# A change to a kernel

A Trainium2 kernel in Tile for eight cores. Each change is traced through the code before it is run; then its result is given, and at the end why.

## The inputs

From the reference program:

~~~python
kernel_name = 'mk_adaln_d1_jaxref_r8_9bf67d'
~~~

The reference program's inputs, by name, type and shape, before any split over the cores:

~~~text
L0_attn_x: bfloat16 [4, 256, 256]
L0_attn_Wq: bfloat16 [256, 256]
L0_attn_bq: bfloat16 [256]
L0_attn_Wk: bfloat16 [256, 256]
L0_attn_bk: bfloat16 [256]
L0_attn_Wv: bfloat16 [256, 256]
L0_attn_bv: bfloat16 [256]
L0_attn_Wo: bfloat16 [256, 256]
L0_attn_bo: bfloat16 [256]
L0_ffn_gate_kernel: bfloat16 [256, 8]
L0_ffn_w0_kernel: bfloat16 [8, 256, 512]
L0_ffn_w1_kernel: bfloat16 [8, 256, 512]
L0_ffn_wo_kernel: bfloat16 [8, 512, 256]
L0_c: bfloat16 [4, 256]
L0_wmod: bfloat16 [256, 1536]
~~~

## The kernel

This version passes the check below.

~~~python
import concourse.bass as bass
from concourse import mybir
from concourse.libnrt import (
    PhysicalAddress,
    get_dma_mask_from_physical,
    logical_to_physical_core_id,
)
AF = mybir.ActivationFunctionType
ALU = mybir.AluOpType
AX = mybir.AxisListType
ET = mybir.EngineType
BF = mybir.dt.bfloat16
F32 = mybir.dt.float32
N_EXPERTS = 8
BANK = 2048
def input_shard_spec():
    batch = ("core_a", "core_b")
    return {"L0_attn_x": (batch, None, None), "L0_c": (batch, None)}
def kernel(tc, ins, outs):
    nc = tc.nc
    with (
        tc.sbuf_pool(name="sb", bufs=1) as sb,
        tc.psum_pool(name="ps", bufs=1) as ps,
        nc.allow_non_contiguous_dma(reason="bias and condition columns"),
        nc.allow_low_precision(reason="bf16 operands"),
    ):
        every = sb.tile([128, 8, 256], BF, name="every")
        with tc.manual_schedule(engines={ET.PE, ET.DVE, ET.Activation, ET.SP, ET.Pool}):
            mine, spid = compute(tc, nc, sb, ps, ins, outs)
        gather(tc, nc, every, mine, spid, outs[0])
def gather(tc, nc, every, mine, spid, out):
    with tc.collective(replica_groups=[list(range(8))], shared_outs=[every[:]], sems=1) as cc:
        (recv,) = cc.sems
        for arm in tc.SwitchCoreId([ET.Pool], n=256):
            rank = arm.logical % 8
            me = int(arm) % 128
            core = lambda r: logical_to_physical_core_id(arm.logical - rank + r, arm.node_id_4, trn_type="TRN2")
            if rank == 0:
                cc.wait_entry_barrier(synchronizes=[])
                total = sum(bin(get_dma_mask_from_physical(core(r), me)).count("1") for r in range(1, 8))
                cc.wait_inc(recv, total, acquire=[every[:]])
            else:
                pa = PhysicalAddress.from_phys(core(0))
                cc.remote_dma(
                    every[:, rank, :], mine[:], remote_sem=recv, pid=pa.pnc, routing_id=pa.rid,
                    dma_engine_mask=get_dma_mask_from_physical(me, core(0)),
                )
    o_view = out.rearrange("b (h p) d -> p (b h) d", p=128)
    nc.scalar.dma_start(out=o_view[:, 0, :], in_=mine[:])
    nc.sync.dma_start(out=o_view[:, 1:8, :], in_=every[:, 1:8, :], cond=spid == 0)
def rsqrt(dve, pool, out, var, tmp, mhalf):
    dve.tensor_scalar_add(tmp, var, 1e-5)
    pool.tensor_tensor(out, tmp, mhalf, op=ALU.pow)
def compute(tc, nc, sb, ps, ins, outs):
    pe, dve, act, pool = nc.tensor, nc.vector, nc.scalar, nc.gpsimd
    def bank(name, shape, b, dtype=F32):
        return ps.tile(shape, dtype, name=name, offset=b * BANK)
    def tile(name, shape, dtype=BF):
        return sb.tile(shape, dtype, name=name)
    x, c, wmod = ins["L0_attn_x"], ins["L0_c"], ins["L0_wmod"]
    x_sb = tile("x_sb", [128, 2, 256])
    nc.sync.dma_start(out=x_sb[:], in_=x[0].rearrange("(t p) d -> p t d", p=128))
    cT = tile("cT", [128, 2])
    act.dma_start(out=cT[:], in_=c[0].rearrange("(k p) -> p k", p=128))
    wm = tile("wm", [128, 2, 1536])
    wm_src = wmod.rearrange("(k p) n -> p k n", p=128)
    def load_mod(lo, hi):
        nc.sync.dma_start(out=wm[:, :, lo:hi], in_=wm_src[:, :, lo:hi])
    def load_w(name):
        t = tile("w" + name, [128, 2, 256])
        nc.sync.dma_start(out=t[:], in_=ins["L0_attn_W" + name].rearrange("(k p) n -> p k n", p=128))
        return t
    bpad = tile("bpad", [1, 2, 16, 32])
    brow = tile("brow", [1, 2, 256])
    def load_bpad(i, name):
        nc.sync.dma_start(out=bpad[:, i, :, 0:16], in_=ins["L0_attn_b" + name].rearrange("(h j) -> h j", j=16).unsqueeze(0))
    def load_b(i, name):
        nc.sync.dma_start(out=brow[:, i, :], in_=ins["L0_attn_b" + name][:].unsqueeze(0))
    warm = tile("warm", [128, 512])
    dve.memset(warm[:], 0.0)
    wq_pad = tile("wq_pad", [128, 2, 16, 32])
    wk_pad = tile("wk_pad", [128, 2, 16, 32])
    mpad = tile("mpad", [128, 4, 2, 4, 32])
    v_sb = tile("v_sb", [128, 2, 16, 17])
    one = tile("one", [1, 128])
    dve.memset(bpad[:, :, :, 16:32], 0.0)
    dve.memset(bpad[:, 1, :, 16:17], 1.0)
    dve.memset(one[:], 1.0)
    dve.memset(wk_pad[:], 0.0)
    dve.memset(wq_pad[:], 0.0)
    mhalf = tile("mhalf", [128, 2], F32)
    onef = tile("onef", [128, 1], F32)
    pool.memset(mhalf[:], -0.5)
    pool.memset(onef[:], 1.0)
    eps = tile("eps", [128, 1], F32)
    pool.memset(eps[:], 1e-5)
    ident = tile("ident", [128, 128])
    pool.memset(ident[:], 1.0)
    pool.affine_select(
        out=ident[:], in_=ident[:], compare_op=ALU.is_equal, fill=0.0, base=0,
        pattern=[[-1, 128]], channel_multiplier=1,
    )
    pool.memset(mpad[:], 0.0)
    pool.memset(v_sb[:, :, :, 16:17], 1.0)
    ppid = pe.partition_id()
    load_mod(0, 512)
    wk = load_w("k")
    wq = load_w("q")
    load_bpad(1, "k")
    load_bpad(0, "q")
    wv = load_w("v")
    load_mod(512, 1536)
    wo = load_w("o")
    load_b(0, "v")
    load_b(1, "o")
    gate = tile("gate", [128, 2, 8])
    nc.sync.dma_start(out=gate[:], in_=ins["L0_ffn_gate_kernel"].rearrange("(k p) n -> p k n", p=128))
    w0s, w1s, wos = ([tile(f"{n}_{e}", [128, k, m]) for e in range(N_EXPERTS)] for n, k, m in (("w0", 2, 512), ("w1", 2, 512), ("wo", 4, 256)))
    def load_e(n, t, e):
        nc.sync.dma_start(out=t[e][:], in_=ins[f"L0_ffn_{n}_kernel"][e].rearrange("(k p) n -> p k n", p=128))
    for e in range(N_EXPERTS):
        load_e("w0", w0s, e)
        load_e("w1", w1s, e)
        if e < 4:
            load_e("wo", wos, e)
        if e > 0 and e < 5:
            load_e("wo", wos, 3 + e)
    spid = nc.sync.partition_id()
    def warm_up(b, n, cols=512):
        w_ps = bank(f"warm_ps{b}", [128, 512], b)
        for _ in range(n):
            pe.matmul(w_ps[:, 0:cols], warm[:, 0:128], warm[:, 0:cols], start=True, stop=True)
    warm_up(7, 5)
    cth = tile("cth", [128, 2], F32)
    sc = tile("sc", [128, 2])
    act.activation(cth[:], cT[:], AF.Tanh, scale=0.5)
    st1 = tile("st1", [128, 2, 6], F32)
    mv1 = tile("mv1", [128, 2, 2], F32)
    ve1 = tile("ve1", [128, 2], F32)
    rs1 = tile("rs1", [128, 2], F32)
    dve.bn_stats(st1[:, 0, :], x_sb[:, 0, :])
    dve.bn_stats(st1[:, 1, :], x_sb[:, 1, :])
    dve.bn_aggr(mv1[:, 0, :], st1[:, 0, :])
    dve.bn_aggr(mv1[:, 1, :], st1[:, 1, :])
    dve.scalar_tensor_tensor(sc[:], cth[:], 1.0, cT[:], op0=ALU.add, op1=ALU.mult)
    rsqrt(dve, pool, rs1[:], mv1[:, :, 1], ve1[:], mhalf[:])
    xc = tile("xc", [128, 2, 256])
    dg = tile("dg", [128, 2, 128])
    dve.tensor_scalar(xc[:, 0, :], x_sb[:, 0, :], mv1[:, 0, 0:1], None, op0=ALU.subtract)
    dve.tensor_scalar(xc[:, 1, :], x_sb[:, 1, :], mv1[:, 1, 0:1], None, op0=ALU.subtract)
    for t in range(2):
        dve.tensor_scalar(dg[:, t, :], ident[:], rs1[:, t : t + 1], None, op0=ALU.mult)
    sc_bc = tile("sc_bc", [128, 2, 128])
    pool.tensor_copy(sc_bc[:], sc[:].unsqueeze(2).broadcast_to([128, 2, 128]))
    modT_ps = bank("modT_ps", [128, 8], 0)
    def mod_cols(dst, j0, j1):
        for j in range(j0, j1):
            for k in range(2):
                pe.matmul(dst[:, j - j0 : j - j0 + 1], wm[:, k, j * 128 : j * 128 + 128], sc[:, k : k + 1], start=k == 0, stop=k == 1)
    mod_cols(modT_ps, 0, 4)
    modT = tile("modT", [128, 8], F32)
    act.mul(modT[:, 0:2], modT_ps[:, 0:2], 0.5)
    act.activation(modT[:, 2:4], modT_ps[:, 2:4], AF.Identity, scale=0.5, bias=onef[:])
    dve.tensor_copy(wk_pad[:, :, :, 0:16], wk[:].rearrange("p k (h j) -> p k h j", j=16))
    dve.tensor_copy(wq_pad[:, :, :, 0:16], wq[:].rearrange("p k (h j) -> p k h j", j=16))
    warm_up(7, 1)
    warm_up(7, 1, 128)
    hT = tile("hT", [128, 2, 256])
    hT_ps = [bank(f"hT_ps{k}", [128, 256], 2 + k) for k in range(2)]
    for t in range(2):
        for k in (1, 0):
            pe.matmul(hT_ps[k][:, t * 128 : t * 128 + 128], xc[:, t, k * 128 : k * 128 + 128], dg[:, t, :], start=True, stop=True)
    act.activation(hT[:, 1, :], hT_ps[1][:], AF.Identity, scale=modT[:, 3:4], bias=modT[:, 1:2])
    dve.tensor_scalar(hT[:, 0, :], hT_ps[0][:], modT[:, 2:3], modT[:, 0:1], op0=ALU.mult, op1=ALU.add)
    own = bass.ds((ppid % 2) * 128, 128)
    q_ps = bank("q_ps", [128, 4, 128], 1)
    k_ps = [bank(f"k_ps{ch}", [128, 256], 4 + ch) for ch in range(4)]
    q_sb = tile("q_sb", [128, 4, 128])
    k_sb = tile("k_sb", [128, 4, 256])
    def head_cols(w, k, ch):
        return w[:, k, ch * 4 : ch * 4 + 4, :].rearrange("p h j -> p (h j)")
    def bias_row(b, ch):
        return bpad[:, b, ch * 4 : ch * 4 + 4, :].rearrange("o h j -> o (h j)")
    kb = tile("kb", [128, 4], F32)
    for ch in range(4):
        pe.matmul(modT_ps[:, 4 + ch : 5 + ch], bias_row(1, ch), one[:, 0:1], start=True, stop=True)
    dve.tensor_copy(kb[:], modT_ps[:, 4:8])
    pe.matmul(q_ps[:], warm[:, 0:128], warm[:], start=True, stop=False, skip_group_check=True)
    for ch in range(4):
        pe.matmul(q_ps[:, ch, :], bias_row(0, ch), one[:, 0:128], start=False, stop=False, skip_group_check=True)
    graw = tile("graw", [128, 2, 256], F32)
    gs = tile("gs", [128, 2, 256], F32)
    gt = tile("gt", [128, 2, 256], F32)
    g = tile("g", [128, 2, 256], F32)
    wo_ga = tile("wo_ga", [128, 2, 256])
    bo_ga = tile("bo_ga", [1, 256])
    def gate_cols(g_ps, j):
        for k in range(2):
            pe.matmul(g_ps, sc_bc[:, k, :], wm[:, k, j * 256 : j * 256 + 256], start=k == 0, stop=k == 1)
    def clamp(i, parts):
        if 0 in parts:
            pool.tensor_scalar(gs[:, i, :], graw[:, i, :], 0.0, 0.5, op0=ALU.is_ge, op1=ALU.subtract)
            pool.tensor_mul(gt[:, i, :], graw[:, i, :], gs[:, i, :])
        if 1 in parts:
            pool.tensor_scalar(gt[:, i, :], gt[:, i, :], 0.125, 4.0, op0=ALU.max, op1=ALU.mult)
        if 2 in parts:
            pool.tensor_mul(g[:, i, :], gt[:, i, :], gs[:, i, :])
    def q_proj(ch):
        for k in (1, 0):
            pe.matmul(q_ps[:, ch, :], head_cols(wq_pad, k, ch), hT[:, k, own], start=False, stop=k == 0, skip_group_check=True)
    def k_proj(ch):
        for k in (1, 0):
            pe.matmul(k_ps[ch][:], head_cols(wk_pad, k, ch), hT[:, k, :], start=k == 1, stop=k == 0)
    def k_copy(ch):
        if ch % 2 == 0:
            dve.tensor_scalar_add(k_sb[:, ch, :], k_ps[ch][:], kb[:, ch : ch + 1])
        else:
            act.activation(k_sb[:, ch, :], k_ps[ch][:], AF.Identity, bias=kb[:, ch : ch + 1])
    k_proj(0)
    k_proj(1)
    for ch in range(4):
        q_proj(ch)
    k_proj(2)
    k_proj(3)
    k_copy(0)
    k_copy(1)
    dve.tensor_copy(q_sb[:, 0:2, :], q_ps[:, 0:2, :])
    act.copy(q_sb[:, 2:4, :], q_ps[:, 2:4, :])
    k_copy(2)
    k_copy(3)
    s_ps = [bank(f"s_ps{i}", [128, 2, 2, 256], 2 * i) for i in range(4)]
    def scores(hf):
        for ch in range(4):
            for gr in (2, 3, 0, 1):
                r = slice(32 * gr, 32 * gr + 32)
                p = slice(64 * (ch % 2), 64 * (ch % 2) + 64)
                pe.matmul(
                    s_ps[2 * hf + gr // 2][p, gr % 2, ch // 2, :], q_sb[r, ch, 64 * hf : 64 * hf + 64], k_sb[r, ch, :],
                    start=True, stop=True,
                )
    scores(0)
    g_ps = bank("g_ps", [128, 2, 256], 4)
    gate_cols(g_ps[:, 0, :], 2)
    gate_cols(g_ps[:, 1, :], 5)
    act.mul(graw[:], g_ps[:], 0.5)
    clamp(0, (0,))
    v_ps = bank("v_ps", [128, 2, 256], 5)
    for t in range(2):
        for k in range(2):
            pe.matmul(v_ps[:, t, :], hT[:, k, t * 128 : t * 128 + 128], wv[:, k, :], start=k == 0, stop=k == 1)
    act.copy(v_sb[:, :, :, 0:16], v_ps[:].rearrange("p t (h j) -> p t h j", j=16))
    m2_ps = bank("m2_ps", [128, 6], 6)
    mod_cols(m2_ps[:, 0:4], 6, 10)
    for k in range(2):
        pe.matmul(m2_ps[:, 4 + k : 5 + k], brow[:, 0, k * 128 : k * 128 + 128], one[:, 0:1], start=True, stop=True)
    warm_up(7, 1)
    bvc = tile("bvc", [128, 2], F32)
    act.mul(modT[:, 4:6], m2_ps[:, 0:2], 0.5)
    act.activation(modT[:, 6:8], m2_ps[:, 2:4], AF.Identity, scale=0.5, bias=onef[:])
    act.copy(bvc[:], m2_ps[:, 4:6])
    rows = [slice(0, 64), slice(64, 128)]
    qm = tile("qm", [128, 2, 4, 64])
    pT = tile("pT", [128, 4, 2, 4, 2, 64])
    att = tile("att", [128, 256])
    attT = tile("attT", [128, 2, 128])
    rsum = tile("rsum", [128, 2, 4, 2], F32)
    def row_max(i):
        s = i % 2
        m_out = mpad[:, i, :, 2 * s : 2 * s + 2, 16].rearrange("p u g -> p g u")
        dve.tensor_reduce(m_out, s_ps[i][:], axis=AX.X, op=ALU.max, negate=True)
    def shift(i):
        hf, s = i // 2, i % 2
        m_ps = bank(f"m_ps{i}", [128, 4, 64], 2 * i)
        pe.matmul(m_ps[:], ident[:], q_sb[:, :, rows[hf]], start=True, stop=False, skip_group_check=True)
        for u in range(2):
            pe.matmul(
                m_ps[:, 2 * u : 2 * u + 2, :].rearrange("p j q -> p (j q)"), mpad[:, i, u].rearrange("p h j -> p (h j)"), ident[:],
                start=False, stop=True, skip_group_check=True,
            )
        (dve.tensor_copy if i == 3 else act.copy)(qm[rows[s], hf], m_ps[rows[s]])
    def shifted(i):
        hf, s = i // 2, i % 2
        st = bank(f"st_ps{i}", [128, 2, 4, 2, 64], 2 * i)
        for ch in range(4):
            for kc in range(2):
                for gg in range(2):
                    r = slice(64 * s + 32 * gg, 64 * s + 32 * gg + 32)
                    pe.matmul(st[:, gg, ch, kc, :], k_sb[r, ch, kc * 128 : kc * 128 + 128], qm[r, hf, ch, :], start=True, stop=True)
        return st
    def probs(i, st):
        act.activation(pT[:, i], st[:], AF.Exp, scale=1.0 / 16.0)
    o_ps = {}
    def weighted(i):
        hf, s = i // 2, i % 2
        o_ps[i] = bank(f"o_ps{i}", [128, 4, 2, 17], 2 * i)
        for ch in range(4):
            for gg in range(2):
                h = 4 * ch + 2 * s + gg
                for kc in range(2):
                    pe.matmul(o_ps[i][rows[hf], ch, gg, :], pT[:, i, gg, ch, kc, :], v_sb[:, kc, h, :], start=kc == 0, stop=kc == 1)
    def normalize(i):
        hf, s = i // 2, i % 2
        r = rows[hf]
        dve.reciprocal(rsum[r, s], o_ps[i][r, :, :, 16])
        a = att[r, :].rearrange("p (c s g d) -> p c s g d", c=4, s=2, g=2)[:, :, s]
        dve.tensor_mul(a, o_ps[i][r, :, :, 0:16], rsum[r, s].unsqueeze(3).broadcast_to([64, 4, 2, 16]))
    x1 = {}
    def x1_start(hf):
        x1[hf] = bank(f"x1_{hf}", [128, 256], 1 - hf)
        x_own = x_sb[:, bass.ds(ppid % 2, 1), :].rearrange("p o d -> p (o d)")
        pe.matmul(x1[hf][:], ident[:], x_own, start=True, stop=False, skip_group_check=True)
    def att_transpose(hf):
        r = rows[hf]
        t_ps = bank(f"t_ps{hf}", [128, 2, 64], 3 + 2 * hf, BF)
        for k in range(2):
            pe.transpose(t_ps[:, k, :], att[r, k * 128 : k * 128 + 128], ident[r, r])
        dve.tensor_tensor(attT[:, :, r], t_ps[:], bvc[:].unsqueeze(2).broadcast_to([128, 2, 64]), op=ALU.add)
    def x1_finish(hf):
        r = rows[hf]
        pe.matmul(x1[hf][r, :], one[:, 0:64], bo_ga[:], start=False, stop=False, skip_group_check=True)
        for k in range(2):
            pe.matmul(x1[hf][r, :], attT[:, k, r], wo_ga[:, k, :], start=False, stop=k == 1, skip_group_check=True)
    st2 = tile("st2", [128, 6], F32)
    mv2 = tile("mv2", [128, 2], F32)
    ve2 = tile("ve2", [128, 1], F32)
    rs2 = tile("rs2", [128, 1], F32)
    xc2 = tile("xc2", [128, 256])
    dg2 = tile("dg2", [128, 64])
    h2T = tile("h2T", [128, 2, 128])
    x1_sb = tile("x1_sb", [128, 256], F32)
    def stats(hf):
        r = rows[hf]
        dve.bn_stats(st2[r], x1[hf][r])
        dve.bn_aggr(mv2[r], st2[r])
        rsqrt(dve, pool, rs2[r], mv2[r, 1:2], ve2[r], mhalf[r, 0:1])
    def center(hf):
        r = rows[hf]
        dve.tensor_scalar(xc2[r], x1[hf][r], mv2[r, 0:1], None, op0=ALU.subtract)
    def diag(hf):
        r = rows[hf]
        dve.tensor_scalar(dg2[r], ident[r, r], rs2[r], None, op0=ALU.mult)
    def h2_transpose(hf):
        r = rows[hf]
        h2_ps = bank(f"h2_ps{hf}", [128, 2, 64], 3 - 2 * hf)
        for k in (1, 0):
            pe.matmul(h2_ps[:, k, :], xc2[r, k * 128 : k * 128 + 128], dg2[r], start=True, stop=True)
        act.activation(h2T[:, 1, r], h2_ps[:, 1, :], AF.Identity, scale=modT[:, 7:8], bias=modT[:, 5:6])
        dve.tensor_scalar(h2T[:, 0, r], h2_ps[:, 0, :], modT[:, 6:7], modT[:, 4:5], op0=ALU.mult, op1=ALU.add)
    N_SPLIT = 4
    h_banks = ((4, 5), (6, 7), (2, 3))
    its = [tile(f"it_{e}", [128, 4, 128]) for e in range(N_EXPERTS)]
    jobs = []
    def hidden(e, r=slice(0, 128)):
        n = r.stop - r.start
        b0, b1 = h_banks[len(jobs) % 3]
        h0 = bank(f"h0_{len(jobs)}", [128, 4, n], b0)
        h1 = bank(f"h1_{len(jobs)}", [128, 4, n], b1)
        jobs.append((e, r, n, h0, h1, len(jobs)))
        for h, ws in ((h0, w0s), (h1, w1s)):
            for m in range(4):
                for k in range(2):
                    pe.matmul(h[:, m, :], ws[e][:, k, m * 128 : m * 128 + 128], h2T[:, k, r], start=k == 0, stop=k == 1)
    def gated(j):
        e, r, n, h0, h1, _ = jobs[j]
        s0 = tile(f"s0_{j}", [128, 4, n])
        act.activation(s0[:], h0[:], AF.Silu)
        dve.tensor_mul(its[e][:, :, r], s0[:], h1[:])
    acc = tile("acc", [128, 256], F32)
    cw = tile("cw", [128, 8], F32)
    mine = tile("mine", [128, 256])
    w2g = {}
    def combine(e):
        y = bank(f"y_{e}", [128, 256], 4 if e == N_EXPERTS - 1 else e % 2)
        w2 = w2g.get(e, wos[e])
        for m in range(4):
            pe.matmul(y[:], its[e][:, m, :], w2[:, m, :], start=m == 0, stop=m == 3)
        if e == 0:
            dve.tensor_scalar_mul(acc[:], y[:], cw[:, 0:1])
        else:
            dst = mine if e == N_EXPERTS - 1 else acc
            dve.scalar_tensor_tensor(dst[:], y[:], cw[:, e : e + 1], acc[:], op0=ALU.mult, op1=ALU.add)
    iota8 = tile("iota8", [128, 8], F32)
    lg = tile("lg", [128, 8], F32)
    top = tile("top", [128, 8], F32)
    idx = tile("idx", [128, 8], mybir.dt.uint32)
    idf = tile("idf", [128, 2], F32)
    dl = tile("dl", [128, 1], F32)
    th = tile("th", [128, 1], F32)
    w12 = tile("w12", [128, 2], F32)
    cw2 = tile("cw2", [128, 8], F32)
    junk = tile("junk", [128, 1], F32)
    row_max(0)
    row_max(1)
    shift(0)
    scores(1)
    row_max(2)
    row_max(3)
    clamp(0, (1, 2))
    st0 = shifted(0)
    act.activation(pT[:, 0, 0], st0[:, 0], AF.Exp, scale=1.0 / 16.0)
    shift(1)
    act.activation(pT[:, 0, 1], st0[:, 1], AF.Exp, scale=1.0 / 16.0)
    pool.tensor_mul(wo_ga[:], wo[:], g[:, 0, :].unsqueeze(1).broadcast_to([128, 2, 256]))
    pool.tensor_mul(bo_ga[:], brow[:, 1, :], g[0:1, 0, :])
    shift(2)
    probs(1, shifted(1))
    weighted(0)
    normalize(0)
    probs(2, shifted(2))
    shift(3)
    warm_up(1, 1)
    weighted(1)
    probs(3, shifted(3))
    act.activation(junk[:], onef[:], AF.Silu)
    normalize(1)
    x1_start(0)
    weighted(2)
    att_transpose(0)
    normalize(2)
    x1_finish(0)
    stats(0)
    warm_up(3, 1)
    weighted(3)
    x1_start(1)
    normalize(3)
    center(0)
    att_transpose(1)
    x1_finish(1)
    act.copy(x1_sb[rows[0]], x1[0][rows[0]])
    diag(0)
    h2_transpose(0)
    clamp(1, (0,))
    stats(1)
    center(1)
    hidden(0, rows[0])
    gated(0)
    diag(1)
    hidden(1, rows[0])
    gated(1)
    hidden(2, rows[0])
    h2_transpose(1)
    act.copy(x1_sb[rows[1]], x1[1][rows[1]])
    clamp(1, (1, 2))
    gb = g[:, 1, :]
    for e in range(N_EXPERTS - 3, N_EXPERTS):
        w2g[e] = tile(f"w2g_{e}", [128, 4, 256])
        pool.tensor_mul(w2g[e][:], wos[e][:], gb.unsqueeze(1).broadcast_to([128, 4, 256]))
    for e in range(8):
        dve.memset(iota8[:, e : e + 1], float(e))
    gated(2)
    hidden(3, rows[0])
    hidden(0, rows[1])
    l_ps = bank("l_ps", [128, 8], 1)
    for k in range(2):
        pe.matmul(l_ps[:], h2T[:, k, :], gate[:, k, :], start=k == 0, stop=k == 1)
    gated(3)
    dve.tensor_copy(lg[:], l_ps[:])
    dve.max(top[:], lg[:])
    dve.tensor_sub(dl[:], top[:, 0:1], top[:, 1:2])
    dve.max_index(idx[:], top[:], lg[:])
    gated(4)
    act.activation(th[:], dl[:], AF.Tanh, scale=0.5)
    hidden(1, rows[1])
    dve.tensor_copy(idf[:], idx[:, 0:2])
    dve.tensor_scalar(w12[:, 0:1], th[:], 0.5, 0.5, op0=ALU.mult, op1=ALU.add)
    dve.tensor_scalar(w12[:, 1:2], th[:], -0.5, 0.5, op0=ALU.mult, op1=ALU.add)
    gated(5)
    dve.tensor_scalar(cw[:], iota8[:], idf[:, 0:1], w12[:, 0:1], op0=ALU.is_equal, op1=ALU.mult)
    dve.tensor_scalar(cw2[:], iota8[:], idf[:, 1:2], w12[:, 1:2], op0=ALU.is_equal, op1=ALU.mult)
    dve.tensor_add(cw[:], cw[:], cw2[:])
    combine(0)
    for e in (2, 3):
        hidden(e, rows[1])
        gated(e + 4)
        combine(e - 1)
    for e in range(4, N_EXPERTS):
        hidden(e)
        gated(e + 4)
        combine(e - 1)
        if e == N_EXPERTS - 3:
            dve.tensor_mul(acc[:], acc[:], gb)
            dve.tensor_add(acc[:], acc[:], x1_sb[:])
    combine(N_EXPERTS - 1)
    return mine, spid
~~~

## The check

Each version is built for the chip and then run in the instruction-level simulator with its race detector on. The run must end, and the outputs must be finite and agree with the reference within bounds. A version can fail by a data race, a semaphore race, a deadlock, NaN or inf, wrong values, a read of memory that it has not written, or a refusal by the build. The simulator fills memory that was never written with NaN and refuses most reads of bytes that still belong to an earlier tile. Tile gives a tile its slot at its first write; tiles of one tag take their slots in the order in which the code first writes them, while other ready work may be reordered; a deadlock over slots is found when the kernel is built.

## Change 1, to the kernel above

~~~diff
--- before.py
+++ after.py
@@ -216,18 +216,13 @@
             dve.tensor_scalar_add(k_sb[:, ch, :], k_ps[ch][:], kb[:, ch : ch + 1])
         else:
             act.activation(k_sb[:, ch, :], k_ps[ch][:], AF.Identity, bias=kb[:, ch : ch + 1])
-    k_proj(0)
-    k_proj(1)
     for ch in range(4):
         q_proj(ch)
-    k_proj(2)
-    k_proj(3)
-    k_copy(0)
-    k_copy(1)
-    dve.tensor_copy(q_sb[:, 0:2, :], q_ps[:, 0:2, :])
-    act.copy(q_sb[:, 2:4, :], q_ps[:, 2:4, :])
-    k_copy(2)
-    k_copy(3)
+    for ch in range(4):
+        k_proj(ch)
+    act.copy(q_sb[:], q_ps[:])
+    for ch in range(4):
+        k_copy(ch)
     s_ps = [bank(f"s_ps{i}", [128, 2, 2, 256], 2 * i) for i in range(4)]
     def scores(hf):
         for ch in range(4):
@@ -253,7 +248,6 @@
     mod_cols(m2_ps[:, 0:4], 6, 10)
     for k in range(2):
         pe.matmul(m2_ps[:, 4 + k : 5 + k], brow[:, 0, k * 128 : k * 128 + 128], one[:, 0:1], start=True, stop=True)
-    warm_up(7, 1)
     bvc = tile("bvc", [128, 2], F32)
     act.mul(modT[:, 4:6], m2_ps[:, 0:2], 0.5)
     act.activation(modT[:, 6:8], m2_ps[:, 2:4], AF.Identity, scale=0.5, bias=onef[:])
@@ -317,13 +311,14 @@
         dve.tensor_tensor(attT[:, :, r], t_ps[:], bvc[:].unsqueeze(2).broadcast_to([128, 2, 64]), op=ALU.add)
     def x1_finish(hf):
         r = rows[hf]
-        pe.matmul(x1[hf][r, :], one[:, 0:64], bo_ga[:], start=False, stop=False, skip_group_check=True)
         for k in range(2):
-            pe.matmul(x1[hf][r, :], attT[:, k, r], wo_ga[:, k, :], start=False, stop=k == 1, skip_group_check=True)
+            pe.matmul(x1[hf][r, :], attT[:, k, r], wo_ga[:, k, :], start=False, stop=False, skip_group_check=True)
+        pe.matmul(x1[hf][r, :], one[:, 0:64], bo_ga[:], start=False, stop=True, skip_group_check=True)
     st2 = tile("st2", [128, 6], F32)
     mv2 = tile("mv2", [128, 2], F32)
     ve2 = tile("ve2", [128, 1], F32)
     rs2 = tile("rs2", [128, 1], F32)
+    nm2 = tile("nm2", [128, 1], F32)
     xc2 = tile("xc2", [128, 256])
     dg2 = tile("dg2", [128, 64])
     h2T = tile("h2T", [128, 2, 128])
@@ -332,10 +327,15 @@
         r = rows[hf]
         dve.bn_stats(st2[r], x1[hf][r])
         dve.bn_aggr(mv2[r], st2[r])
+        if hf == 0:
+            pool.tensor_scalar_mul(nm2[r], mv2[r, 0:1], -1.0)
         rsqrt(dve, pool, rs2[r], mv2[r, 1:2], ve2[r], mhalf[r, 0:1])
     def center(hf):
         r = rows[hf]
-        dve.tensor_scalar(xc2[r], x1[hf][r], mv2[r, 0:1], None, op0=ALU.subtract)
+        if hf == 0:
+            act.activation(xc2[r], x1[hf][r], AF.Identity, bias=nm2[r])
+        else:
+            dve.tensor_scalar(xc2[r], x1[hf][r], mv2[r, 0:1], None, op0=ALU.subtract)
     def diag(hf):
         r = rows[hf]
         dve.tensor_scalar(dg2[r], ident[r, r], rs2[r], None, op0=ALU.mult)
@@ -408,37 +408,37 @@
     normalize(0)
     probs(2, shifted(2))
     shift(3)
-    warm_up(1, 1)
+    x1_start(0)
     weighted(1)
     probs(3, shifted(3))
-    act.activation(junk[:], onef[:], AF.Silu)
     normalize(1)
-    x1_start(0)
-    weighted(2)
+    warm_up(0, 1)
     att_transpose(0)
-    normalize(2)
     x1_finish(0)
     stats(0)
-    warm_up(3, 1)
+    weighted(2)
+    normalize(2)
+    warm_up(0, 1)
+    x1_start(1)
     weighted(3)
-    x1_start(1)
     normalize(3)
     center(0)
+    diag(0)
     att_transpose(1)
+    h2_transpose(0)
+    act.copy(x1_sb[rows[0]], x1[0][rows[0]])
+    act.activation(junk[:], onef[:], AF.Silu)
+    clamp(1, (0,))
     x1_finish(1)
-    act.copy(x1_sb[rows[0]], x1[0][rows[0]])
-    diag(0)
-    h2_transpose(0)
-    clamp(1, (0,))
     stats(1)
     center(1)
     hidden(0, rows[0])
     gated(0)
     diag(1)
     hidden(1, rows[0])
-    gated(1)
     hidden(2, rows[0])
     h2_transpose(1)
+    gated(1)
     act.copy(x1_sb[rows[1]], x1[1][rows[1]])
     clamp(1, (1, 2))
     gb = g[:, 1, :]
~~~

### Trace

1. The hunks in order.
 - Projections: `q_proj` ×4 first (bank 1), then `k_proj` ×4 (banks 4–7). One `act.copy(q_sb[:], q_ps[:])` replaces a DVE half and an ACT half. `k_copy` ×4 follows.
 - `warm_up(7, 1)` after `m2_ps` is removed (bank 7).
 - `x1_finish`: the `bo_ga` matmul moves behind the two `wo_ga` matmuls and takes `stop=True`.
 - New SBUF tile `nm2` [128,1] F32, written on Pool in `stats(0)`. `center(0)` moves from DVE to ACT with `bias=nm2[r]`.
 - Tail: `x1_start(0)` (bank 1) moves ahead of `weighted(1)`; `warm_up(1,1)` and `warm_up(3,1)` go; two `warm_up(0,1)` come (bank 0). `weighted(2)` and `normalize(2)` move behind `stats(0)`; `x1_start(1)` goes before `weighted(3)`; `diag(0)` and `h2_transpose(0)` move earlier, and `junk`, `x1_finish(1)` and `gated(1)` move later.

2. Projections. Does `q_proj` still accumulate onto its bias? `q_ps` is opened by the warm matmul with `start=True`, and the bias matmuls follow with `start=False`; both are printed before the loop and unchanged. Then, for ch 0, k=1 and k=0 add with `start=False`. The k groups open in banks 4, 5, 6, 7, and a start clears only its own bank, so bank 1 keeps its bits. `k_ps[3]` takes bank 7 from `warm_ps7`, which nobody reads; both writers are PE. Every column ch 0..3 of `q_ps` is written before the copy.

3. `act.copy(q_sb[:], q_ps[:])`: source [128,4,128] F32 is 2048 B, one bank; destination BF in SBUF, the same shape. This is legal for ACT. It comes before `scores(0)`, which writes `s_ps0` (4096 B, banks 0–1) over `modT_ps` and `q_ps`. The last reads of those are `kb` and this copy, both earlier in the code, so the new owner of the bytes can be ordered behind them. `k_copy(0..3)` fills all of `k_sb` before the first `scores`.

4. Removing `warm_up(7,1)`: bank 7 passes from `k_ps3` directly to `s_ps3` in `scores(1)`. `k_ps3` was read by `k_copy(3)` on ACT, and Tile generates the dependence between that read and the new writer. No reader wanted the warm data.

5. `x1_finish` order. For hf=0: `x1_start(0)` writes all 128 partitions of bank 1 with `start=True`. Then attT k=0, k=1 and bo_ga add on rows 0–63. Could anything clear bank 1's bits in between? The PE instructions between are `weighted(1)` (bank 2), `shifted(3)` (banks 6–7), `warm_up(0,1)` (bank 0) and the transposes into `t_ps0` (bank 3). None touches bank 1. A sum of three terms does not depend on their order beyond fp32 rounding.

6. A K=1 matmul now follows K=128 matmuls into one bank. Could row tiles collide there? The Trainium skill's TensorE page states that matmuls start and end in program order, while its PSUM page warns about different row tiles in one bank. The K=1 operand and the K=128 operand both begin at partition 0, so neither sits in a separate disjoint row tile. `q_ps` mixes the two in both directions (warm K=128, bias K=1, projection K=128). The suspicion finds no footing.

7. Bank 1 for the early `x1_start(0)`. The previous owner is `st_ps0`, banks 0–1, [128,2,4,2,64]. Its gg=1 half is bank 1, read by `act.activation(pT[:, 0, 1], st0[:, 1], ...)`, well earlier. `weighted(0)` already read `pT[:,0]`. `o_ps0` is 136 fp32 in bank 0 only, so no live byte is taken.

8. The first `warm_up(0,1)`: 512 columns over bank 0, owned by `o_ps0`. Its readers are `normalize(0)`'s reciprocal and multiply on DVE, issued before. The second `warm_up(0,1)` repeats the name `warm_ps0`; `warm_up(7,1)` directly followed by `warm_up(7,1,128)` has the same form. `x1_start(1)` then takes bank 0 with `start=True`, PE after PE. From there to `x1_finish(1)` PE writes banks 6 (`weighted(3)`), 5 (`t_ps1`) and 3 (`h2_ps0`); the `x1_1` bits survive.

9. Who writes `nm2` before ACT reads it? `stats(0)`: `bn_aggr` writes `mv2[0:64]`, then Pool writes `nm2[0:64] = mv2[0:64,0:1] * -1.0`. Pool touches SBUF only. `center(0)` reads `nm2[0:64]`, the same rows. For hf=1 nothing writes rows 64–127, and `center(1)` takes the `else` branch and reads `mv2`. Identity with scale 1 and bias −mean equals subtracting the mean. Input is PSUM F32, output BF in SBUF, bias a [64,1] pointer; all are legal for ACT.

10. Moved reads in attention. `att_transpose(0)` reads `att[0:64]`, whose columns come from `normalize(0)` (s=0) and `normalize(1)` (s=1); both precede it. `att_transpose(1)` needs i=2 and 3, also earlier. `t_ps0` takes bank 3 from `st_ps1` (banks 2–3), read by `probs(1)`. `t_ps1` takes bank 5 from `st_ps2`, read by `probs(2)`. `o_ps2` is bank 4 and `o_ps3` bank 6; their probs come before.

11. `h2_transpose(0)`: `h2_ps0` takes bank 3 from `t_ps0`, whose reader is the `attT` add in `att_transpose(0)`. `xc2[0:64]` comes from `center(0)` and `dg2[0:64]` from `diag(0)`, both before it. The copy `x1_sb[rows[0]]` reads `x1_0` in bank 1 before `h2_transpose(1)` claims bank 1 (3−2=1). Then `l_ps` takes bank 1 after the `h2_ps1` reads.

12. Hidden banks: job 0 uses 4,5 (last readers `normalize(2)` and `att_transpose(1)`); job 1 uses 6,7 (`normalize(3)`); job 2 uses 2,3 (`normalize(1)` and `h2_transpose(0)`); job 3 uses 4,5 after `gated(0)`. `gated(1)` still precedes job 4, the next user of 6,7. `x1_1` in bank 0 is copied before `y_0`.

13. Could the engines wait in a ring? ACT: `center(0)` waits on Pool `nm2`, which waits on DVE `bn_aggr`, which waits on PE `x1_finish(0)`, which waits on DVE `attT` and PE work listed earlier. PE `h2_transpose(0)` waits on ACT `center(0)` and DVE `diag(0)`; `diag(0)` waits on Pool's pow of `stats(0)`. On DVE, `diag(0)` stands behind `normalize(3)`, which needs only `weighted(3)`, earlier on PE. Each wait points backwards in code order, so no ring forms.

14. ACT in `center(0)` may run beside DVE reads of other banks: `normalize(3)` bank 6, the `attT` add bank 5. `bn_stats` of the same bank precedes it through `nm2`. The `junk` Silu moves with its inputs unchanged; the table load is the compiler's task.

15. Weighing: no fault was found. The riskiest new access is ACT's read of `nm2[r]` in `center(0)`, closed by `pool.tensor_scalar_mul(nm2[r], mv2[r, 0:1], -1.0)` under the same `hf == 0`. Next is the bank 0 reuse, closed by `normalize(0)` standing earlier. The forecast is a pass.

Verdict before the run: it passes the check (chance of passing: 92 in 100).

### Result

The version passed the check.

## Why change 1 passed

A near version deadlocked:

~~~text
concourse.bass_interp.DeadlockException: Deadlock detected!
Tile h2_ps1_678 (needed by I-679, InstMatmult from kernel.py::346) is waiting for a slot of tag 'offset=2048 bytes=2048 bufs=1 align_bytes=32' of pool 'ps' (bufs=1); all of that tag's slots are held by x1_0_503.
If the tiles on a line above must be live at the same time, raise bufs= for their tag or give some of them another tag.
If tiles on the same bytes must be live at the same time, give one of them other bytes, for example with offset= or a larger ring window.
Core 0, ins I-680, InstMatmult from kernel.py::346 deadlocked waiting for instruction I-679, InstMatmult from kernel.py::346 to start in instruction I-680
[cut]
~~~

From that version to this one:

~~~diff
--- before.py
+++ after.py
@@ -427,4 +427,5 @@
     att_transpose(1)
     h2_transpose(0)
+    act.copy(x1_sb[rows[0]], x1[0][rows[0]])
     act.activation(junk[:], onef[:], AF.Silu)
     clamp(1, (0,))
@@ -439,5 +440,4 @@
     h2_transpose(1)
     gated(1)
-    act.copy(x1_sb[rows[0]], x1[0][rows[0]])
     act.copy(x1_sb[rows[1]], x1[1][rows[1]])
     clamp(1, (1, 2))
~~~

The tightest place is PSUM bank 1. `x1_start(hf)` uses `bank(f"x1_{hf}", [128, 256], 1 - hf)`, so `x1_0` is in bank 1. `h2_transpose(hf)` uses `3 - 2 * hf`, so `h2_ps1` is also in bank 1. `h2_ps1` can only take the bank once every access to `x1_0` is behind it.

Those accesses are the matmuls of `x1_start(0)` and `x1_finish(0)`, `bn_stats`, `center(0)` and `act.copy(x1_sb[rows[0]], x1[0][rows[0]])`. The copy is the last in the code, and here it stands right behind `h2_transpose(0)`, ahead of `h2_transpose(1)`.

The near version put that copy behind `h2_transpose(1)` and `gated(1)`. Its message says `h2_ps1_678` waits for the slot at `offset=2048` (bank 1), held by `x1_0_503`. The late copy kept `x1_0` live. The printed part of the message names the matmuls I-679 and I-680 but not the copy; that the ring closes through ACT's order is likely: the activation inside `h2_transpose(1)` reads `h2_ps1` and precedes the copy. That this tag has one slot comes from the message (`bufs=1`); that the slot is held until the old tile's last access follows from how Tile releases a tile, which depends on all of its accessors.

The trace in hindsight. The forecast was right. Step 11 decided it: the copy "reads `x1_0` in bank 1 before `h2_transpose(1)` claims bank 1 (3−2=1)", which is exactly the ordering the near version broke. Step 15 ranks `nm2` and bank 0 as the riskiest accesses and passes over this handover, a matter of emphasis. Step 13's ring check lists engine waits but does not repeat the bank 1 slot; step 11 had covered it. Recounted: `s_ps0` is 2·2·256·4 = 4096 B, `q_ps` 2048 B, `o_ps0` 4·2·17 = 136 fp32. The pass settles in the simulator the doubts about the `nm2` bias, bank 0 reuse and the `x1_finish` order; on a chip these are not run.

To carry over. When work is reordered around PSUM tiles placed by fixed offset, list for each shared bank the old tile's last reader, evacuation copies included, and check that it stands in the code before the next tile's first write.
